# A change to a kernel

A Trainium2 kernel in raw Bass. Each change is traced through the code before it is run; then its result is given, and at the end why.

## The inputs

From the reference program:

~~~python
kernel_name = 'mk_perceiver_d1_seqx_r2_eb7e4a'
~~~

The reference program's inputs, by name, type and shape:

~~~text
x: float32 [8, 64, 512]
ctx_1024: float32 [8, 1601, 512]
L0_xattn_Wq: float32 [512, 512]
L0_xattn_bq: float32 [512]
L0_xattn_Wkv: float32 [512, 1024]
L0_xattn_bkv: float32 [1024]
L0_xattn_Wproj: float32 [512, 512]
L0_xattn_bproj: float32 [512]
L0_attn_WQ: float32 [16, 512, 64]
L0_attn_WK: float32 [16, 512, 64]
L0_attn_WV_down: float32 [16, 512, 64]
L0_attn_WV_up: float32 [16, 64, 512]
L0_ffn_Wg: float32 [512, 8]
L0_ffn_bg: float32 [8]
L0_ffn_W1: float32 [8, 512, 2048]
L0_ffn_b1: float32 [8, 2048]
L0_ffn_W2: float32 [8, 2048, 512]
L0_ffn_b2: float32 [8, 512]
~~~

## The kernel

This version passes the check below. Parts that the changes do not touch are left out, as marked.

~~~python
import math
from contextlib import ExitStack
import concourse.bass as bass
from concourse import mybir
from concourse.alu_op_type import AluOpType as ALU
ACT = mybir.ActivationFunctionType
F32 = mybir.dt.float32
FR = mybir.dt.float32r
BF16 = mybir.dt.bfloat16
I32 = mybir.dt.int32
AX = mybir.AxisListType
def f32(ap):
    return ap.bitcast(F32)
def perceiver_kernel(nc, x_in, ctx_in, Wq, bq, Wkv, bkv, Wproj, bproj,
                     WQ, WK, WVd, WVu, Wg, bg, W1, b1, W2, b2, out):
    B, S, D = x_in.shape
    CK = ctx_in.shape[1]
    P = 128
    T = B * S
    TT = T // P
    KC = D // P
    NH = 16
    HD = D // NH
    NP = NH // 2
    QK_SCALE = HD ** -0.5
    NT = -(-CK // P)
    TAIL = CK - (NT - 1) * P
    assert T == 512 and D == 512 and NT == 13 and 0 < TAIL < P
    CHUNK = [(0, 7), (7, 6)]
    SUBS = [[(0, 4), (4, 3)], [(7, 3), (10, 3)]]
    VALID = [7 * P, 5 * P + TAIL]
# ... lines 32 to 34 left out
    PIECES = [sum(KC + n for _, n in subs) for subs in SUBS]
# ... lines 36 to 48 left out
    with ExitStack() as whole:
        sems = {}
        def sem(name):
            if name not in sems:
                sems[name] = whole.enter_context(nc.semaphore(name))
            return sems[name]
        base = -(-nc.sbuf_base // 64) * 64
        def sb(at, name, shape, dt=F32):
            return nc.alloc_sbuf_tensor_at(name, shape, dt, offset=base + at)
# ... lines 58 to 69 left out
        psS_row = psS[:, :, :].rearrange("p a c -> p (a c)")
        psT = [ps(f"ps_turn{i}", [P, 512]) for i in range(3)]
        psO = ps("ps_out", [P, 512])
        def bank(i):
            return psS[:, i, :] if i < 4 else (psT + [psO])[i - 4][:, :]
        ident = sb(0, "ident", [P, P])
        EARLY, LATE, END = 512, 79520, 212640
        def norm_vector(dve, n, x, xn, tmp, tiles=range(TT), prepare=None, between=None):
            done = sem("ln_step")
            at = [7 * (n - 1)]
            def link(ins):
                at[0] += 1
                ins.then_inc(done, 1)
                dve.wait_ge(done, at[0])
# ... lines 84 to 93 left out
            nc.vector.tensor_scalar(ve[:, g], mv[:, g, 1], EPS, None, ALU.add).then_inc(sem("ln_var"), 1)
# ... lines 95 to 105 left out
            ins.then_inc(sem("ln_done"), 1)
# ... lines 107 to 117 left out
            return last
        P_BANKS = (4, 5)
        C_BANK = 6
# ... lines 121 to 128 stand in the diff
        Wkv_raw = sb(LATE + 4 * KC * 2 * D, "Wkv_raw", [P, KC, 2 * D])
        Ks0 = late("Ks0", [P, NP, WIDE[0]], FR)
        Vs0 = late("Vs0", [P, CHUNK[0][1], NP, P], FR)
# ... lines 132 to 149 left out
        Pr = early("Pr", [P, 2, VALID[0]])
        PT = early("PT", [P, CHUNK[0][1], 2, P], FR)
        U = early("U", [P, NP, P])
        Qs_hi = early("Qs_hi", [P, NP, P], FR)
        Qs_lo = early("Qs_lo", [P, NP, P], FR)
        stat = early("stat", [P, 2, 2, NP])
        BE = B - 1
# ... lines 157 to 167 left out
        top7 = early("top7", [P, NP])
        part7 = early("part7", [P, 2, NP])
        factor7 = early("factor7", [P, 2, NP])
        SLOTS2 = 4
        SH, SD = WQ.shape[0], WQ.shape[2]
        HH = SH // 2
        OLD = BE * S
        slot_at = [LATE, LATE + 16384, LATE + 40960, LATE + 57344]
        W2_hi = [sb(at, f"sW_hi{i}", [P, KC, HH * SD], FR) for i, at in enumerate(slot_at)]
        W2_lo = [sb(at + 8192, f"sW_lo{i}", [P, KC, HH * SD], FR) for i, at in enumerate(slot_at)]
        W2_raw = [sb(at + 8192, f"sW_raw{i}", [P, KC, HH * SD]) for i, at in enumerate(slot_at)]
        x_sum = sb(LATE + 32768, "x_sum", [P, TT, D])
        Wp_lo = sb(LATE + 40960, "Wp_lo", [P, KC, D], FR)
        Wp_raw = sb(LATE + 40960, "Wp_raw", [P, KC, D])
        Wp_hi = sb(LATE + 49152, "Wp_hi", [P, KC, D], FR)
        oT_hi = sb(LATE + 57344, "oT_hi", [P, KC, T], FR)
        oT_lo = sb(LATE + 65536, "oT_lo", [P, KC, T], FR)
        oR = sb(LATE + 73728, "oR", [P, 2, KC, OLD])
        o7 = sb(LATE + 88064, "o7", [P, 2, 2, KC, S])
        X7 = sb(LATE + 92160, "X7", [P, 2, 2 * KC, S])
        small = area(LATE + 96256, LATE + 102400)
        lnt2 = (small("st2", [P, TT, 6]), small("mv2", [P, TT, 2]), small("ve2", [P, TT]),
                small("rt2", [P, TT]), small("rs2", [P, TT]))
        bvc = small("bvc", [P, KC])
        spread7 = small("spread7", [P, 2, P])
# ... lines 193 to 198 stand in the diff
        sdiag = small("sdiag", [P, SG])
        ssum = small("ssum", [P, SG])
        attn = small("attn", [P, HH, TT])
        oA = [sb(LATE + 102400, "oA0", [P, 2, KC, OLD]), sb(LATE + 118784, "oA1", [P, 2, KC, OLD])]
        bpr = sb(LATE + 116736, "bpr", [P, D])
        xn2 = sb(LATE + 102400, "xn2", [P, TT, D])
        Ks, Vs = (Ks0, Ks1), (Vs0, Vs1)
# ... lines 206 to 225 left out
        def turns_before(b, c):
            return b * (2 * TURNS_UNIT) + TURNS_FIRST + c * TURNS_UNIT
# ... lines 228 to 233 left out
        LAST_TURNS = 2 * NP + KC
# ... lines 235 to 237 left out
        def program(block):
# ... lines 239 to 248 left out
            def load_queries(sp, b, half):
                pairs = slice(4 * half, 4 * half + 4)
                for part, dst in enumerate((Qs_hi, Qs_lo)):
                    src = q_dram[part].rearrange("(j h r) t -> h r j t", h=2, r=HD)
                    for h in range(2):
                        for twice in range(2):
                            r0 = 64 * twice + HD * h
                            sp.dma_start(f32(dst[r0:r0 + HD, pairs, S * h:S * (h + 1)]),
                                         src[h][:, pairs, bass.ds(b * S, S)]).then_inc(sem(f"q_in{half}"), 16)
            def store_outputs(sp, b, c):
                sp.wait_ge(sem("o_summed"), pairs_before(b, c) + NP + 1)
                for twice in range(2):
                    for h in range(2):
                        r0 = 64 * twice + HD * h
                        sp.dma_start(o_dram[c][:, r0:r0 + HD, bass.ds(b * S, S)].rearrange("j r t -> r j t"),
                                     U[r0:r0 + HD, :, S * h:S * (h + 1)]).then_inc(sem("u_free"), 16)
# ... lines 265 to 286 left out
                sp.sem_inc(sem("u_free"), 1)
# ... lines 288 to 295 left out
                    sp.wait_ge(sem("s_made"), pairs_before(b, 1) + 4)
# ... lines 297 to 299 left out
                    sp.wait_ge(sem("s_made"), pairs_before(b, 1) + NP)
# ... lines 301 to 321 left out
            def _(act):
# ... lines 323 to 327 left out
                def kv_hi(n, acc, c, piece):
# ... lines 329 to 331 left out
                    act.wait_ge(sem("kv_made"), n + 1)
# ... lines 333 to 337 left out
                    else:
                        M = tile_rows(t0 + i)
# ... lines 340 to 346 left out
                def wkv_hi(half, k):
                    cols = slice(D * half, D * half + D)
# ... lines 349 to 380 left out
                for m in range(KC):
                    act.wait_ge(sem("q_scaled"), m + 1)
                    nc.scalar.copy(q_hi[:, m, :], q_sb[:, m, :]).then_inc(sem("q_hi"), 1)
# ... lines 384 to 389 left out
                act.sem_inc(sem("p_exp"), 1)
                def unit(b, c, turn0, ctx, beside=None):
                    kv0, pair0 = kv_before(b, c), pairs_before(b, c)
                    first = slots_of(1 - c)
                    def probs_hi(i, q):
                        n = turn_of_probs(i, q, ctx)
                        acc = bank(P_BANKS[q])
                        tiles = prob_groups(c)[q]
                        full = [t for t in tiles if tile_rows(CHUNK[c][0] + t) == P]
                        act.wait_ge(sem("turned"), turn0 + n + 1)
                        ins = nc.scalar.copy(PT[:, full[0]:full[-1] + 1, 0, :],
                                             acc[:, 0:P * len(full)].rearrange("p (t r) -> p t r", r=P))
                        if len(full) < len(tiles):
                            ins = nc.scalar.copy(PT[0:TAIL, tiles[-1], 0, :],
                                                 acc[0:TAIL, P * len(full):P * len(tiles)])
                        ins.then_inc(sem("turn_hi"), 1)
                    for i in range(STEPS):
                        if i >= 1:
                            probs_hi(i, 0)
# ... lines 409 to 415 stand in the diff
                            for n in range(first[i], first[i + 1]):
                                kv_hi(kv0 + n, kv_bank(1 - c, n), 1 - c, n)
                                if n == first[i] and i < ctx:
                                    cc, s = (1 - c, 1) if i < KC else (c, 0)
                                    ctx_hi(turn0 + turn_of_ctx(i), bank(C_BANK), cc, s, i % KC)
                        if beside:
                            beside(i)
# ... lines 423 to 431 left out
            def _(dve):
                def ctx_lo(n, acc, c, s, k):
                    valid, _ = sub_cols(c, s)
                    dve.wait_ge(sem("turn_hi"), n + 1)
                    nc.vector.tensor_tensor(cT_lo[s][:, k, 0:valid], acc[:, 0:valid],
                                            f32(cT_hi[s][:, k, 0:valid]), ALU.subtract).then_inc(sem("turn_lo"), 1)
                def kv_lo(n, acc, c, piece):
# ... lines 439 to 455 left out
                    ins.then_inc(sem("kv_lo"), 1)
# ... lines 457 to 460 left out
                def wkv_lo(half, k):
                    cols = slice(D * half, D * half + D)
# ... lines 463 to 498 left out
                for m in range(KC):
                    dve.wait_ge(sem("q_made"), m + 1)
                    nc.vector.tensor_scalar(q_sb[:, m, :], bank(Q_BANKS[m]), bqc[:, m:m + 1], QK_SCALE,
                                            ALU.add, ALU.mult).then_inc(sem("q_scaled"), 1)
                for m in range(KC):
                    dve.wait_ge(sem("q_hi"), m + 1)
                    nc.vector.tensor_tensor(q_lo[:, m, :], q_sb[:, m, :], f32(q_hi[:, m, :]), ALU.subtract) \
                        .then_inc(sem("q_split"), 1)
                for k in range(KC):
                    first_kv_lo(8 + k)
                    first_ctx_lo(3 * KC + k, 1, 0, k)
                for n in range(12, KV_FIRST):
# ... lines 511 to 519 stand in the diff
                        tiles = prob_groups(c)[q]
                        full = [t for t in tiles if tile_rows(CHUNK[c][0] + t) == P]
                        dve.wait_ge(sem("turn_hi"), turn0 + n + 1)
                        ins = nc.vector.tensor_tensor(PT[:, full[0]:full[-1] + 1, 1, :],
                                                      acc[:, 0:P * len(full)].rearrange("p (t r) -> p t r", r=P),
                                                      f32(PT[:, full[0]:full[-1] + 1, 0, :]), ALU.subtract)
                        if len(full) < len(tiles):
                            ins = nc.vector.tensor_tensor(PT[0:TAIL, tiles[-1], 1, :],
                                                          acc[0:TAIL, P * len(full):P * len(tiles)],
# ... lines 529 to 541 stand in the diff
                                if n == first[i] and i < ctx:
                                    cc, s = (1 - c, 1) if i < KC else (c, 0)
# ... lines 544 to 551 stand in the diff
                            beside(i)
                    if c == 1 and not beside:
                        dve.wait_ge(sem("p_exp"), pair0 + NP + 1)
                        nc.vector.tensor_copy(stats[:, bass.ds(b, 1), :, :, :].rearrange("p b x c j -> p (b x c j)"),
                                              stat[:, :, :, :].rearrange("p x c j -> p (x c j)")) \
                            .then_inc(sem("stats_kept"), 1)
                        dve.wait_ge(sem("stats_kept"), b + 1)
                with dve.Fori(0, BE) as b:
# ... lines 560 to 566 stand in the diff
            @block.tensor
            def _(pe):
                def turn_ctx(n, acc, b, c, s, k):
# ... lines 570 to 573 left out
                    for i in range(tiles):
                        M = tile_rows(t0 + i)
# ... lines 576 to 579 left out
                def make_kv(acc, c, piece):
                    kind, s, i = piece_of(c, piece)
                    t0, _ = SUBS[c][s]
                    if kind == "K":
                        _, wide = sub_cols(c, s)
                        cols = slice(i * P, (i + 1) * P)
# ... lines 586 to 588 left out
                    else:
                        M = tile_rows(t0 + i)
                        rows = slice(i * P, i * P + M)
# ... lines 592 to 594 left out
                    ins.then_inc(sem("kv_made"), 1)
# ... lines 596 to 609 left out
                        pe.wait_ge(sem("ln_done"), 1)
# ... lines 611 to 623 left out
                ins.then_inc(sem("kv_made"), 1)
                for n in range(1, 8):
                    if n >= 3:
                        pe.wait_ge(sem("kv_lo"), n - 2 if n < 7 else n - 1)
# ... lines 628 to 641 left out
                for m in range(KC):
# ... lines 643 to 647 left out
                    cols = slice(m * P, (m + 1) * P)
# ... lines 649 to 651 left out
                for n in range(8, KV_FIRST):
                    pe.wait_ge(sem("kv_lo"), n - 1)
# ... lines 654 to 656 left out
                pe.wait_ge(sem("q_scaled"), KC)
                def unit(b, c, turn0, ctx, beside=None):
# ... lines 659 to 673 stand in the diff
                            pe.wait_ge(sem("p_exp"), pair0 + i + 1)
                        pe.wait_ge(sem("turn_lo"), turn0 + (q - 1 if i == 1 else turn_of_probs(i - 1, q, ctx) + 1))
# ... lines 676 to 682 left out
                    def outputs(i):
                        if i == 1:
                            pe.wait_ge(sem("kv_lo"), kv0)
                        pe.wait_ge(sem("turn_lo"), turn0 + turn_of_probs(i, 1, ctx) + 1)
                        pe.wait_ge(sem("o_summed"), pair0 + i)
                        for t in range(CHUNK[c][1]):
                            M = tile_rows(CHUNK[c][0] + t)
                            ins = nc.tensor.matmul(psO_heads, Vs[c][0:M, t, i - 1, :],
                                                   PT[0:M, t, :, :].rearrange("p a r -> p (a r)"),
# ... lines 692 to 702 stand in the diff
                                if n in (0, KC + SUBS[1 - c][0][1]):
                                    pe.wait_ge(sem("turn_lo"), turn0 + (turn_of_ctx(KC - 1) + 1 if n else 0))
                                make_kv(kv_bank(1 - c, n), 1 - c, n)
                                if n == first[i] and i < ctx:
# ... lines 707 to 754 left out
            before = use - (8 if use < USE_T[1] else 4)
            return before if before >= 0 else None
# ... lines 757 to 768 stand in the diff
            if kind == "U":
                rows = WVu[heads].rearrange("n d e -> (n d) e")
            for k in range(KC):
                if kind == "U":
                    ins = sp.dma_start(W2_raw[w % SLOTS2][:, k, :], rows[k * P:(k + 1) * P, :])
                else:
                    W = {"Q": WQ, "K": WK, "V": WVd}[kind]
                    ins = sp.dma_start(W2_raw[w % SLOTS2][:, k, :].rearrange("p (n d) -> p n d", d=SD),
                                       W[heads, k * P:(k + 1) * P, :].rearrange("n p d -> p n d"))
                ins.then_inc(sem(f"sw_in{w % SLOTS2}"), 16)
# ... lines 779 to 784 stand in the diff
                    for part in range(2):
# ... lines 786 to 798 stand in the diff
            sp.wait_ge(sem("kv_made"), KV_LAST + KC + SUBS[1][0][1])
            load_old_outputs(0)
            sp.wait_ge(sem("f_turned"), 1)
            for c in range(2):
# ... lines 803 to 811 stand in the diff
                    for h in range(2):
                        r0 = 64 * jj + HD * h
                        src = r_dram[c, h].rearrange("(m jj) t -> jj m t", jj=2)[jj][:, 0:OLD]
# ... lines 815 to 837 stand in the diff
                                        base=0, pattern=[[0, 2], [1, SD]], channel_multiplier=-1) \
                    .then_inc(sem("masks_ready"), 1)
                nc.gpsimd.affine_select(out=diag[rows, :], in_=diag[rows, :], compare_op=ALU.not_equal, fill=1.0,
                                        base=0, pattern=[[1, SD]], channel_multiplier=-1) \
                    .then_inc(sem("masks_ready"), 1)
                for jj in range(2):
# ... lines 844 to 854 stand in the diff
                for c in range(2):
                    nc.gpsimd.tensor_tensor(oA[c][:, 0, m, :], oA[c][:, 0, m, :], oR[:, c, m, :], ALU.mult) \
                        .then_inc(sem("o_scaled"), 1)
                pool.wait_ge(sem("o_scaled"), 2 * m + 2)
                nc.gpsimd.tensor_tensor(oA[0][:, 0, m, :], oA[0][:, 0, m, :], oA[1][:, 0, m, :], ALU.add) \
                    .then_inc(sem("o_joined"), 1)
        def scalar_factors(act, i):
            if i == 1:
                act.wait_ge(sem("f_shifted"), 1)
                nc.scalar.activation(part_f[:, :, :, :], part_f[:, :, :, :], ACT.Exp).then_inc(sem("f_exp"), 1)
            elif i == 5:
                act.wait_ge(sem("f_made"), 1)
                nc.scalar.copy(factorT[:, :], bank(C_BANK)[:, 0:P]).then_inc(sem("f_turned"), 1)
        def scalar_old_hi(act, m):
            act.wait_ge(sem("bv_in"), 16)
            act.wait_ge(sem("o_joined"), m + 1)
# ... lines 871 to 892 stand in the diff
            norm_scalar(act, 2, lnt2, FIRST_TILES)
            turned_hi(0)
# ... lines 895 to 899 left out
            nc.scalar.copy(x2T_hi[:, :, LAST], psS[:, :, LAST]).then_inc(sem("x2_hi"), 1)
        def vector_factors(dve, i):
            if i == 0:
# ... lines 903 to 905 left out
                nc.vector.tensor_tensor(part_f[:, :, :, :], top[:, :, :].unsqueeze(2).broadcast_to([P, BE, 2, NP]),
                                        stats[:, :, 0, :, :], ALU.subtract).then_inc(sem("f_shifted"), 1)
            elif i == 2:
# ... lines 909 to 915 left out
                nc.vector.reciprocal(whole_s[:, :, :], whole_s[:, :, :]).then_inc(sem("f_step"), 1)
                dve.wait_ge(sem("f_step"), 4)
                dve.wait_ge(sem("f_zeroed"), 1)
                for c in range(2):
                    nc.vector.tensor_tensor(
                        factor[:, NP * B * c:NP * B * (c + 1)].rearrange("p (j b) -> p b j", b=B)[:, 0:BE, :],
                        part_f[:, :, c, :], whole_s[:, :, :], ALU.mult).then_inc(sem("factors"), 1)
        def vector_old_lo(dve, m):
            dve.wait_ge(sem("oT_hi"), m + 1)
            nc.vector.scalar_tensor_tensor(out=oT_lo[:, m, 0:OLD], in0=oA[0][:, 0, m, :], scalar=bvc[:, m:m + 1],
# ... lines 926 to 989 stand in the diff
            dve.wait_ge(sem("x_1"), TT)
            norm_vector(dve, 3, x_sum, xn2, lnt2, LAST_TILE)
            for k in range(KC):
                dve.wait_ge(sem("x2_hi"), k + 1)
                nc.vector.tensor_tensor(x2T_lo[:, k, FIRST], bank(X_BANKS[k])[:, FIRST], f32(x2T_hi[:, k, FIRST]),
                                        ALU.subtract).then_inc(sem("x2_lo"), 1)
            dve.wait_ge(sem("x2_hi"), KC + 1)
            nc.vector.tensor_tensor(x2T_lo[:, :, LAST], psS[:, :, LAST], f32(x2T_hi[:, :, LAST]),
                                    ALU.subtract).then_inc(sem("x2_lo"), 1)
            dve.wait_ge(sem("ln_done"), 3)
            nc.vector.tensor_tensor(x_sum[:, :, :], x_sum[:, :, :], xn2[:, :, :], ALU.add) \
                .then_inc(sem("x_doubled"), 1)
        def tensor_factors(pe, i):
            if i == 5:
                pe.wait_ge(sem("factors"), 2)
                pe.wait_ge(sem("turn_lo"), turns_before(BE, 0) + turn_of_ctx(KC - 1) + 1)
                nc.tensor.matmul(bank(C_BANK)[:, 0:P], factor[:, :], ident[:, :],
                                 is_transpose=True, start=True, stop=True).then_inc(sem("f_made"), 1)
        def project(pe, t, ms):
            cols = slice(t * P, (t + 1) * P)
            for m in ms:
                if t == 0:
                    pe.wait_ge(sem("oT_lo"), m + 1)
                nc.tensor.matmul(bank(O_BANKS[t]), oT_hi[:, m, cols], Wp_hi[:, m, :], start=(m == 0), stop=False)
                nc.tensor.matmul(bank(O_BANKS[t]), oT_hi[:, m, cols], Wp_lo[:, m, :], start=False, stop=False)
                ins = nc.tensor.matmul(bank(O_BANKS[t]), oT_lo[:, m, cols], Wp_hi[:, m, :], start=False,
# ... lines 1016 to 1042 stand in the diff
                for t in FIRST_TILES:
                    ins = nc.tensor.matmul(bank(X_BANKS[k])[:, t * P:(t + 1) * P], xn2[:, t, k * P:(k + 1) * P],
                                           ident[:, :], is_transpose=True, start=True, stop=True)
                ins.then_inc(sem("x2_turned"), 1)
            pe.wait_ge(sem("ln_done"), 3)
# ... lines 1048 to 1052 left out
        def sync_heads(sp):
            sp.wait_ge(sem("proj_made"), TT)
# ... lines 1055 to 1059 left out
            sp.wait_ge(sem("zeros_set"), 1)
            for rows_of in (sorted_x, sorted_out):
                sp.dma_start(rows_of.rearrange("(r p) d -> p r d", p=P),
                             zeros[:, :].unsqueeze(1).broadcast_to([P, ROWS, D])).then_inc(sem("sorted_zeroed"), 16)
        def pool_heads(pool):
            def split_lo(w):
                pool.wait_ge(sem("sw_hi"), w + 1)
                nc.gpsimd.tensor_tensor(W2_lo[w % SLOTS2][:, :, :], W2_raw[w % SLOTS2][:, :, :],
                                        f32(W2_hi[w % SLOTS2][:, :, :]), ALU.subtract).then_inc(sem("sw_lo"), 1)
            def diagonal(half):
                pool.wait_ge(sem("s_masked"), half + 1)
                nc.gpsimd.tensor_tensor(on_diag, SC[:, :, :], diag[:, :].unsqueeze(1).broadcast_to([P, SG, SD]),
# ... lines 1072 to 1080 stand in the diff
            pool.wait_ge(sem("x_doubled"), 1)
            diagonal(0)
            split_lo(6)
            split_lo(7)
            diagonal(1)
        def scalar_heads(act):
            def q_hi_of(half, j):
                use = USE_Q[half] + j
                act.wait_ge(sem("b_made"), use + 1)
                nc.scalar.copy(QT_hi[:, j, :], use_bank(use)).then_inc(sem("b_hi"), 1)
            def k_hi_of(half, j):
                use = USE_K[half] + j
                act.wait_ge(sem("b_made"), use + 1)
                nc.scalar.copy(KT_hi[:, j, :], use_bank(use)).then_inc(sem("b_hi"), 1)
            def v_hi_of(half, j):
                use = USE_T[half] + j
                act.wait_ge(sem("b_made"), use + 1)
                nc.scalar.copy(vT_hi[half][:, j, :], use_bank(use)).then_inc(sem("b_hi"), 1)
            def exp_scores(half):
                act.wait_ge(sem("s_shifted"), 2 * half + 1)
                nc.scalar.activation(SE[:, :, :], SE[:, :, :], ACT.Exp).then_inc(sem("s_exp"), 1)
            def exp_diagonal(half):
                act.wait_ge(sem("s_shifted"), 2 * half + 2)
                nc.scalar.activation(sdiag[:, :], sdiag[:, :], ACT.Exp).then_inc(sem("s_exp"), 1)
# ... lines 1105 to 1129 left out
        def vector_heads(dve):
            step = [0]
            def link(ins):
                step[0] += 1
                ins.then_inc(sem("soft_step"), 1)
                dve.wait_ge(sem("soft_step"), step[0])
# ... lines 1136 to 1147 left out
            def scores_of(half, i):
# ... lines 1149 to 1153 left out
                for h in range(2):
                    rows = slice(64 * h, 64 * h + 64)
# ... lines 1156 to 1190 left out
            dve.wait_ge(sem("masks_ready"), 8)
# ... lines 1192 to 1223 left out
        def tensor_heads(pe):
# ... lines 1225 to 1230 left out
                pe.wait_ge(sem("sw_lo"), w + 1)
                return w % SLOTS2
            def columns(kind, half, use0):
                at = slot_ready(UNITS2.index((kind, half)))
                for j in range(HP):
                    cols = slice(j * P, (j + 1) * P)
# ... lines 1237 to 1239 left out
            def values(half):
                at = slot_ready(UNITS2.index(("V", half)))
                for t in range(TT):
                    cols = slice(t * P, (t + 1) * P)
# ... lines 1244 to 1246 left out
            def score_banks(half, i):
# ... lines 1248 to 1253 left out
                for r in range(2):
                    keys = slice((2 * w + r) * P, (2 * w + r + 1) * P)
                    at = slice(2 * P * r, 2 * P * (r + 1))
                    for n, (K, Q) in enumerate(((KT_hi, QT_hi), (KT_hi, QT_lo), (KT_lo, QT_hi))):
                        for h in range(2):
                            rows = slice(64 * h, 64 * h + 64)
# ... lines 1260 to 1271 left out
            def up(half, t):
                at = slot_ready(UNITS2.index(("U", half)))
                cols = slice(t * P, (t + 1) * P)
# ... lines 1275 to 1304 left out
        NE, _, H = W1.shape
# ... lines 1306 to 1351 left out
        before = gating("before", [P, P], BF16)
# ... lines 1353 to 1356 left out
        earlier = gating("earlier", [P, NE, NE])
# ... lines 1358 to 1474 left out
            nc.gpsimd.memset(before[:, :], 1.0).then_inc(sem("masks_set"), 1)
            nc.gpsimd.memset(ones[:, :], 1.0).then_inc(sem("masks_set"), 1)
            pool.wait_ge(sem("masks_set"), 5)
# ... lines 1478 to 1579 left out
        def vector_experts(dve):
# ... lines 1581 to 1607 left out
            step = [0]
            def link(ins):
                step[0] += 1
                ins.then_inc(sem("gate_step"), 1)
                dve.wait_ge(sem("gate_step"), step[0])
# ... lines 1613 to 1720 left out
        def tensor_experts(pe):
# ... lines 1722 to 1726 left out
            pe.wait_ge(sem("ln_done"), 4)
# ... lines 1728 to 1732 left out
            pe.wait_ge(sem("ln_done"), 5)
# ... lines 1734 to 1775 left out
            def tile(e, t, change):
                def layer1(q):
                    v = UNIT_OF[("1", q)]
                    pe.wait_ge(sem("wu_lo_done"), e * UNITS + v + 1)
                    cols = slice(q * 512, (q + 1) * 512)
# ... lines 1781 to 1849 left out
~~~

## The check

Each version is built for the chip and then run in the instruction-level simulator with its race detector on. The run must end, and the outputs must be finite and agree with the reference within bounds. A version can fail by a data race, a semaphore race, a deadlock, NaN or inf, wrong values, a read of memory that it has not written, or a refusal by the build. The simulator fills memory that was never written with NaN and refuses most reads of bytes that still belong to an earlier tile.

## Change 1, to the kernel above

~~~diff
--- before.py
+++ after.py
@@ -121,8 +121,8 @@
         Q_BANKS = (0, 1, 7, 0)
         psO_heads = bank(7)[:, 0:2 * P]
         S_AT = [512 - h for h in HALF]
-        def S_cols(c, k0, k1):
-            return psS_row[:, S_AT[c] + k0:S_AT[c] + k1]
+        def S_cols(c, k0, k1, buf=0):
+            return psS_row[:, 1024 * buf + S_AT[c] + k0:1024 * buf + S_AT[c] + k1]
         late = area(LATE, END)
         Wkv_hi = late("Wkv_hi", [P, KC, 2 * D], FR)
         Wkv_lo = late("Wkv_lo", [P, KC, 2 * D], FR)
@@ -193,6 +193,7 @@
         small = area(LATE + 98304, LATE + 102400)
         triu = small("triu", [P, 2, SD])
         diag = small("diag", [P, SD])
+        sel7 = sb(LATE + 98304 + 768, "sel7", [P, 2, 2, P])
         zeros = small("zeros", [P, D])
         SG = HH * TT
         smax = small("smax", [P, SG])
@@ -409,7 +410,7 @@
                             probs_hi(i, 1)
                         if i < NP:
                             act.wait_ge(sem("s_max"), pair0 + i + 1)
-                            nc.scalar.activation(Pr[:, i % 2, 0:VALID[c]], S_cols(c, 0, VALID[c]), ACT.Exp,
+                            nc.scalar.activation(Pr[:, i % 2, 0:VALID[c]], S_cols(c, 0, VALID[c], 0 if ctx else i % 2), ACT.Exp,
                                                  bias=stat[:, 0, c, i:i + 1], accum_out=stat[:, 1, c, i:i + 1]) \
                                 .then_inc(sem("p_exp"), 1)
                         if ctx:
@@ -511,9 +512,13 @@
                     first_kv_lo(n)
                 dve.wait_ge(sem("q_out"), 32)
                 dve.sem_inc(sem("o_summed"), 1)
-                def unit(b, c, turn0, ctx, beside=None):
+                def unit(b, c, turn0, ctx, beside=None, begin=None, between=None):
                     kv0, pair0 = kv_before(b, c), pairs_before(b, c)
                     first = slots_of(1 - c)
+                    def largest(i):
+                        dve.wait_ge(sem("s_made"), pair0 + i + 1)
+                        nc.vector.tensor_reduce(stat[:, 0, c, i:i + 1], S_cols(c, 0, VALID[c], 0 if ctx else i % 2),
+                                                AX.X, ALU.max, negate=True).then_inc(sem("s_max"), 1)
                     def probs_lo(i, q):
                         n = turn_of_probs(i, q, ctx)
                         acc = bank(P_BANKS[q])
@@ -529,13 +534,20 @@
                                                           f32(PT[0:TAIL, tiles[-1], 0, :]), ALU.subtract)
                         ins.then_inc(sem("turn_lo"), 1)
                     for i in range(STEPS):
-                        if i < NP:
-                            dve.wait_ge(sem("s_made"), pair0 + i + 1)
-                            nc.vector.tensor_reduce(stat[:, 0, c, i:i + 1], S_cols(c, 0, VALID[c]), AX.X, ALU.max,
-                                                    negate=True).then_inc(sem("s_max"), 1)
+                        if ctx and i < NP:
+                            largest(i)
+                        elif i == 0:
+                            largest(0)
+                            largest(1)
+                        if begin:
+                            begin(i)
                         if i >= 1:
                             probs_lo(i, 0)
                             probs_lo(i, 1)
+                        if not ctx and 1 <= i < NP - 1:
+                            largest(i + 1)
+                        if between:
+                            between(i)
                         if ctx:
                             for n in range(first[i], first[i + 1]):
                                 kv_lo(kv0 + n, kv_bank(1 - c, n), 1 - c, n)
@@ -544,8 +556,10 @@
                                     ctx_lo(turn0 + turn_of_ctx(i), bank(C_BANK), cc, s, i % KC)
                         if i >= 1:
                             dve.wait_ge(sem("o_made"), pair0 + i)
-                            if i == 1:
-                                dve.wait_ge(sem("u_free"), b * 128 + (128 if beside else 64) * c + 1)
+                            if i == 1 and ctx:
+                                dve.wait_ge(sem("u_free"), b * 128 + 64 * c + 1)
+                            elif i == 1:
+                                dve.wait_ge(sem("o7_turned"), 1)
                             nc.vector.tensor_reduce(U[:, i - 1, :], psO_heads.rearrange("p (a r) -> p r a", a=2),
                                                     AX.X, ALU.add).then_inc(sem("o_summed"), 1)
                         if beside:
@@ -560,7 +574,8 @@
                     unit(b, 0, turns_before(b, 0), 2 * KC)
                     unit(b, 1, turns_before(b, 1), 2 * KC)
                 unit(BE, 0, turns_before(BE, 0), KC, beside=lambda i: vector_factors(dve, i))
-                unit(BE, 1, turns_before(BE, 0) + LAST_TURNS, 0, beside=lambda i: vector_beside(dve, i))
+                unit(BE, 1, turns_before(BE, 0) + LAST_TURNS, 0, beside=lambda i: vector_beside(dve, i),
+                     begin=lambda i: vector_begin(dve, i), between=lambda i: vector_between(dve, i))
                 vector_seam(dve)
                 vector_heads(dve)
                 vector_experts(dve)
@@ -659,15 +674,17 @@
                     kv0, pair0 = kv_before(b, c), pairs_before(b, c)
                     first = slots_of(1 - c)
                     def scores(i):
-                        pe.wait_ge(sem("p_exp"), pair0 + i + 1)
+                        pe.wait_ge(sem("p_exp"), pair0 + (i + 1 if ctx else max(i, 1)))
                         if i == 0:
                             pe.wait_ge(sem("kv_lo"), kv0 - SUBS[c][1][1])
+                        elif i == 1 and not ctx:
+                            pe.wait_ge(sem("kv_lo"), kv0)
                         if c == 0 and i % 4 == 0:
                             pe.wait_ge(sem(f"q_in{i // 4}"), b * 128 + 128)
                         for part, Q in enumerate((Qs_hi, Qs_lo)):
                             for k0, k1 in ((0, HALF[c]), (HALF[c], WIDE[c])):
-                                ins = nc.tensor.matmul(S_cols(c, k0, k1), Q[:, i, :], Ks[c][:, i, k0:k1],
-                                                       start=(part == 0), stop=(part == 1))
+                                ins = nc.tensor.matmul(S_cols(c, k0, k1, 0 if ctx else i % 2), Q[:, i, :],
+                                                       Ks[c][:, i, k0:k1], start=(part == 0), stop=(part == 1))
                         ins.then_inc(sem("s_made"), 1)
                     def turn_probs(i, q):
                         if q == 0:
@@ -692,11 +709,16 @@
                                                    start=(t == 0), stop=(t == CHUNK[c][1] - 1))
                         ins.then_inc(sem("o_made"), 1)
                     for i in range(STEPS):
-                        if i < NP:
+                        if ctx and i < NP:
                             scores(i)
+                        elif i == 0:
+                            scores(0)
+                            scores(1)
                         if i >= 1:
                             turn_probs(i, 0)
                             turn_probs(i, 1)
+                        if not ctx and 1 <= i < NP - 1:
+                            scores(i + 1)
                         if ctx:
                             for n in range(first[i], first[i + 1]):
                                 pe.wait_ge(sem("kv_lo"), kv0 + (n if n == 5 and PIECES[1 - c] == 15 else n - 1))
@@ -757,12 +779,14 @@
         KV_LAST = kv_before(BE, 0)
         PAIRS_0, PAIRS_1 = pairs_before(BE, 0), pairs_before(BE, 1)
         P_EXP_ALL = PAIRS_1 + NP + 1
-        O_BANKS = (2, 3, 6, 0)
+        O_BANKS = (6, 1, 7, 3)
+        O7_BANKS = (6, 2)
         X_BANKS = (4, 5, 6, 7)
         FIRST_TILES, LAST_TILE = range(0, TT - 1), range(TT - 1, TT)
         FIRST, LAST = slice(0, T - P), slice(T - P, T)
         NEW = slice(OLD, T)
-        spread_bank = bank(7).rearrange("p (c m t) -> p c m t", c=2, m=KC)
+        SPREAD_BANK = 0
+        spread_bank = bank(SPREAD_BANK).rearrange("p (c m t) -> p c m t", c=2, m=KC)
         def load_head_weights(sp, w):
             kind, half = UNITS2[w]
             heads = slice(HH * half, HH * half + HH)
@@ -779,6 +803,8 @@
         def head_weights_hi(act, w):
             act.wait_ge(sem(f"sw_in{w % SLOTS2}"), 64 * (w // SLOTS2 + 1))
             nc.scalar.copy(W2_hi[w % SLOTS2][:, :, :], W2_raw[w % SLOTS2][:, :, :]).then_inc(sem("sw_hi"), 1)
+        def o7_bank(c):
+            return bank(O7_BANKS[c])[:, 0:KC * S].rearrange("p (m t) -> p m t", m=KC)
         def sync_seam(sp):
             def load_old_outputs(c):
                 for jj in range(2):
@@ -786,13 +812,6 @@
                         src = o_dram[c].rearrange("(m jj) r t -> jj r m t", jj=2)[jj]
                         sp.dma_start(oA[c][64 * jj:64 * jj + 64, part, :, :], src[64 * part:64 * part + 64, :, 0:OLD]) \
                             .then_inc(sem(f"oA_in{c}"), 16)
-            def move_new_outputs(c):
-                for jj in range(2):
-                    for part in range(2):
-                        for h in range(2):
-                            r0, from0 = 64 * jj + HD * h, 64 * part + HD * h
-                            sp.dma_start(o7[r0:r0 + HD, c, part, :, :],
-                                         U[from0:from0 + HD, jj:NP:2, S * h:S * (h + 1)]).then_inc(sem("u_free"), 16)
             sp.wait_ge(sem("u_free"), 128 * BE + 1)
             sp.wait_ge(sem("turned"), turns_before(BE, 0) + turn_of_ctx(KC - 1) + 1)
             load_old_outputs(1)
@@ -803,9 +822,10 @@
                 sp.dma_start(r_dram[c].rearrange("h j (b t) -> (j b) h t", t=S),
                              factorT[64 * c:64 * c + 64, :].rearrange("p (h t) -> p h t", h=2)) \
                     .then_inc(sem("r_out"), 16)
+            sp.wait_ge(sem("kv_made"), KV_LAST + PIECES[1])
+            load_head_weights(sp, 0)
             sp.wait_ge(sem("o_summed"), PAIRS_0 + NP + 1)
-            sp.wait_ge(sem("kv_made"), KV_LAST + PIECES[1])
-            move_new_outputs(0)
+            sp.dma_start(Wp_raw[:, :, :], Wproj.rearrange("(k p) n -> p k n", p=P)).then_inc(sem("wp_in"), 16)
             sp.wait_ge(sem("r_out"), 32)
             for c in range(2):
                 for jj in range(2):
@@ -815,23 +835,29 @@
                         sp.dma_start(oR[r0:r0 + HD, c, :, :], src.partition_broadcast(HD)).then_inc(sem("oR_in"), 16)
             sp.dma_start(bvc[:, :], bkv[D:2 * D].rearrange("(m p) -> p m", p=P),
                          allow_slow_non_contiguous=True).then_inc(sem("bv_in"), 16)
-            sp.dma_start(Wp_raw[:, :, :], Wproj.rearrange("(k p) n -> p k n", p=P)).then_inc(sem("wp_in"), 16)
             sp.dma_start(x_sum[:, :, :], x_rows).then_inc(sem("x_again"), 16)
             sp.wait_ge(sem("oA_in0"), 64)
             sp.dma_start(bpr[:, :], bproj.partition_broadcast(P)).then_inc(sem("bp_in"), 16)
-            load_head_weights(sp, 0)
             load_head_weights(sp, 1)
-            sp.wait_ge(sem("o_summed"), PAIRS_1 + NP + 1)
-            move_new_outputs(1)
         def pool_seam(pool):
+            for c in (1, 0):
+                pool.wait_ge(sem(f"oA_in{c}"), 64)
+                for m in range(KC):
+                    nc.gpsimd.tensor_tensor(oA[c][:, 0, m, :], oA[c][:, 0, m, :], oA[c][:, 1, m, :], ALU.add) \
+                        .then_inc(sem("o_added"), 1)
             pool.wait_ge(sem("kv_made"), KV_LAST + PIECES[1])
-            pool.wait_ge(sem("o_summed"), PAIRS_0 + NP + 1)
+            nc.gpsimd.memset(sel7[:, :, :, :], 0.0).then_inc(sem("masks_set"), 1)
             nc.gpsimd.memset(triu[:, :, :], 1.0).then_inc(sem("masks_set"), 1)
-            nc.gpsimd.memset(zeros[:, :], 0.0).then_inc(sem("zeros_set"), 1)
             nc.gpsimd.memset(diag[:, :], 0.0).then_inc(sem("masks_set"), 1)
             nc.gpsimd.memset(spread7[:, :, :], 0.0).then_inc(sem("masks_set"), 1)
-            pool.wait_ge(sem("masks_set"), 3)
-            pool.wait_ge(sem("zeros_set"), 1)
+            pool.wait_ge(sem("masks_set"), 4)
+            for part in range(2):
+                for h in range(2):
+                    rows = slice(64 * part + HD * h, 64 * part + HD * (h + 1))
+                    for jj in range(2):
+                        cols = slice(64 * jj + HD * h, 64 * jj + HD * (h + 1))
+                        nc.gpsimd.tensor_copy(sel7[rows, jj, h, cols], ident[rows, rows]).then_inc(sem("sel_ready"), 1)
+            pool.wait_ge(sem("sel_ready"), 8)
             for h in range(2):
                 rows = slice(64 * h, 64 * h + 64)
                 nc.gpsimd.affine_select(out=triu[rows, :, :], in_=triu[rows, :, :], compare_op=ALU.is_ge, fill=0.0,
@@ -844,11 +870,12 @@
                     cols = slice(64 * jj + HD * h, 64 * jj + HD * (h + 1))
                     nc.gpsimd.memset(spread7[rows, jj, cols], 1.0).then_inc(sem("masks_ready"), 1)
             pool.wait_ge(sem("masks_ready"), 8)
-            for c in (1, 0):
-                pool.wait_ge(sem(f"oA_in{c}"), 64)
-                for m in range(KC):
-                    nc.gpsimd.tensor_tensor(oA[c][:, 0, m, :], oA[c][:, 0, m, :], oA[c][:, 1, m, :], ALU.add) \
-                        .then_inc(sem("o_added"), 1)
+            pool.wait_ge(sem("sw_hi"), 1)
+            nc.gpsimd.tensor_tensor(W2_lo[0][:, :, :], W2_raw[0][:, :, :], f32(W2_hi[0][:, :, :]), ALU.subtract) \
+                .then_inc(sem("sw_lo"), 1)
+            pool.wait_ge(sem("wp_hi"), 1)
+            nc.gpsimd.tensor_tensor(Wp_lo[:, :, :], Wp_raw[:, :, :], f32(Wp_hi[:, :, :]), ALU.subtract) \
+                .then_inc(sem("wp_lo"), 1)
             pool.wait_ge(sem("oR_in"), 128)
             for m in range(KC):
                 pool.wait_ge(sem("o_added"), KC + m + 1)
@@ -871,22 +898,26 @@
             nc.scalar.activation(oT_hi[:, m, 0:OLD], oA[0][:, 0, m, :], ACT.Identity, bias=bvc[:, m:m + 1]) \
                 .then_inc(sem("oT_hi"), 1)
         def scalar_beside(act, i):
-            if i == 3:
+            if i == 0:
+                act.wait_ge(sem("o7_turned"), 1)
+                nc.scalar.copy(o7[:, 0, 0, :, :], o7_bank(0)).then_inc(sem("o7_in"), 1)
+            elif i == 1:
+                head_weights_hi(act, 0)
+            elif i == 2:
                 act.wait_ge(sem("wp_in"), 16)
                 nc.scalar.copy(Wp_hi[:, :, :], Wp_raw[:, :, :]).then_inc(sem("wp_hi"), 1)
-            elif i in (4, 5):
-                scalar_old_hi(act, 2 * (i - 4))
-                scalar_old_hi(act, 2 * (i - 4) + 1)
-            elif i == 6:
-                head_weights_hi(act, 0)
-            elif i == 7:
-                act.wait_ge(sem("shifted7"), 1)
-                nc.scalar.activation(part7[:, :, :], part7[:, :, :], ACT.Exp).then_inc(sem("exp7"), 1)
-            elif i == 8:
-                head_weights_hi(act, 1)
+            elif i in (6, 7, 8):
+                if i == 7:
+                    act.wait_ge(sem("shifted7"), 1)
+                    nc.scalar.activation(part7[:, :, :], part7[:, :, :], ACT.Exp).then_inc(sem("exp7"), 1)
+                scalar_old_hi(act, i - 6)
         def scalar_seam(act):
+            act.wait_ge(sem("o7_turned"), 2)
+            nc.scalar.copy(o7[:, 1, 0, :, :], o7_bank(1)).then_inc(sem("o7_in"), 1)
+            scalar_old_hi(act, 3)
             act.wait_ge(sem("joined7"), 1)
-            nc.scalar.copy(oT_hi[:, :, NEW], o7[:, 0, 1, :, :]).then_inc(sem("oT_hi"), 1)
+            nc.scalar.copy(oT_hi[:, :, NEW], o7[:, 0, 1, :, :]).then_inc(sem("new_hi"), 1)
+            head_weights_hi(act, 1)
             def turned_hi(k):
                 act.wait_ge(sem("x2_turned"), k + 1)
                 nc.scalar.copy(x2T_hi[:, k, FIRST], bank(X_BANKS[k])[:, FIRST]).then_inc(sem("x2_hi"), 1)
@@ -926,64 +957,69 @@
                                            in1=f32(oT_hi[:, m, 0:OLD]), op0=ALU.add, op1=ALU.subtract) \
                 .then_inc(sem("oT_lo"), 1)
         def vector_beside(dve, i):
-            if i == 3:
-                dve.wait_ge(sem("wp_hi"), 1)
-                nc.vector.tensor_tensor(Wp_lo[:, :, :], Wp_raw[:, :, :], f32(Wp_hi[:, :, :]), ALU.subtract) \
-                    .then_inc(sem("wp_lo"), 1)
-            elif i in (4, 5):
-                vector_old_lo(dve, 2 * (i - 4))
-                vector_old_lo(dve, 2 * (i - 4) + 1)
-            elif i == 6:
-                dve.wait_ge(sem("x_again"), 16)
-                dve.wait_ge(sem("bp_in"), 16)
-                nc.vector.tensor_tensor(x_sum[:, :, :], x_sum[:, :, :],
-                                        bpr[:, :].unsqueeze(1).broadcast_to([P, TT, D]), ALU.add) \
-                    .then_inc(sem("x_base"), 1)
-            elif i == 7:
+            if i == 6:
                 dve.wait_ge(sem("s_max"), P_EXP_ALL - 1)
                 nc.vector.tensor_tensor(top7[:, :], stat[:, 0, 0, :], stat[:, 0, 1, :], ALU.min) \
                     .then_inc(sem("step7"), 1)
                 dve.wait_ge(sem("step7"), 1)
                 nc.vector.tensor_tensor(part7[:, :, :], top7[:, :].unsqueeze(1).broadcast_to([P, 2, NP]),
                                         stat[:, 0, :, :], ALU.subtract).then_inc(sem("shifted7"), 1)
-        def vector_seam(dve):
-            step = [1]
-            def link(ins):
-                step[0] += 1
-                ins.then_inc(sem("step7"), 1)
-                dve.wait_ge(sem("step7"), step[0])
-            def first_sum(t):
-                dve.wait_ge(sem("proj_made"), t + 1)
-                nc.vector.tensor_tensor(x_sum[:, t, :], x_sum[:, t, :], bank(O_BANKS[t]), ALU.add) \
-                    .then_inc(sem("x_1"), 1)
+            elif i == 7:
+                vector_old_lo(dve, 0)
+        def vector_begin(dve, i):
+            if i < NP:
+                return
             dve.wait_ge(sem("exp7"), 1)
             dve.wait_ge(sem("p_exp"), P_EXP_ALL)
-            link(nc.vector.tensor_tensor(factor7[:, :, :], part7[:, :, :], stat[:, 1, :, :], ALU.mult))
-            link(nc.vector.tensor_tensor(top7[:, :], factor7[:, 0, :], factor7[:, 1, :], ALU.add))
-            link(nc.vector.reciprocal(top7[:, :], top7[:, :]))
-            link(nc.vector.tensor_tensor(factor7[:, :, :], part7[:, :, :],
-                                         top7[:, :].unsqueeze(1).broadcast_to([P, 2, NP]), ALU.mult))
+            for n, ins in enumerate((
+                    lambda: nc.vector.tensor_tensor(factor7[:, :, :], part7[:, :, :], stat[:, 1, :, :], ALU.mult),
+                    lambda: nc.vector.tensor_tensor(top7[:, :], factor7[:, 0, :], factor7[:, 1, :], ALU.add),
+                    lambda: nc.vector.reciprocal(top7[:, :], top7[:, :]),
+                    lambda: nc.vector.tensor_tensor(factor7[:, :, :], part7[:, :, :],
+                                                    top7[:, :].unsqueeze(1).broadcast_to([P, 2, NP]), ALU.mult))):
+                ins().then_inc(sem("step7"), 1)
+                dve.wait_ge(sem("step7"), 2 + n)
+        def vector_between(dve, i):
+            if i < NP:
+                return
             dve.wait_ge(sem("masks_ready"), 8)
             for jj in range(2):
                 of = factor7[:, :, :].rearrange("p c (m jj) -> p (c m) jj", jj=2)[:, :, jj:jj + 1]
                 nc.vector.tensor_tensor(X7[:, jj, :, :], of.broadcast_to([P, 2 * KC, S]),
                                         diag[:, :].unsqueeze(1).broadcast_to([P, 2 * KC, S]), ALU.mult) \
                     .then_inc(sem("x7"), 1)
-            dve.wait_ge(sem("x_base"), 1)
-            first_sum(0)
-            first_sum(1)
-            dve.wait_ge(sem("u_free"), 128 * B + 128 + 1)
-            link(nc.vector.tensor_tensor(o7[:, :, 0, :, :], o7[:, :, 0, :, :], o7[:, :, 1, :, :], ALU.add))
+        def vector_seam(dve):
+            def link(ins):
+                step[0] += 1
+                ins.then_inc(sem("step7"), 1)
+                dve.wait_ge(sem("step7"), step[0])
+            step = [5]
+            def first_sum(t):
+                dve.wait_ge(sem("proj_made"), t + 1)
+                nc.vector.tensor_tensor(x_sum[:, t, :], x_sum[:, t, :], bank(O_BANKS[t]), ALU.add) \
+                    .then_inc(sem("x_1"), 1)
+            vector_old_lo(dve, 1)
+            dve.wait_ge(sem("o7_in"), 2)
             dve.wait_ge(sem("spread7"), 1)
             link(nc.vector.tensor_tensor(o7[:, :, 0, :, :], o7[:, :, 0, :, :], spread_bank, ALU.mult))
             for m in range(KC):
                 ins = nc.vector.scalar_tensor_tensor(out=o7[:, 0, 1, m, :], in0=o7[:, 0, 0, m, :], scalar=bvc[:, m:m + 1],
                                                      in1=o7[:, 1, 0, m, :], op0=ALU.add, op1=ALU.add)
             ins.then_inc(sem("joined7"), 1)
+            vector_old_lo(dve, 2)
+            vector_old_lo(dve, 3)
+            dve.wait_ge(sem("new_hi"), 1)
+            nc.vector.tensor_tensor(oT_lo[:, :, NEW], o7[:, 0, 1, :, :], f32(oT_hi[:, :, NEW]), ALU.subtract) \
+                .then_inc(sem("new_lo"), 1)
+            dve.wait_ge(sem("x_again"), 16)
+            dve.wait_ge(sem("bp_in"), 16)
+            nc.vector.tensor_tensor(x_sum[:, :, :], x_sum[:, :, :],
+                                    bpr[:, :].unsqueeze(1).broadcast_to([P, TT, D]), ALU.add) \
+                .then_inc(sem("x_base"), 1)
+            dve.wait_ge(sem("x_base"), 1)
+            first_sum(0)
+            first_sum(1)
             first_sum(2)
-            dve.wait_ge(sem("oT_hi"), KC + 1)
-            nc.vector.tensor_tensor(oT_lo[:, :, NEW], o7[:, 0, 1, :, :], f32(oT_hi[:, :, NEW]), ALU.subtract) \
-                .then_inc(sem("oT_lo"), 1)
             dve.wait_ge(sem("x_1"), TT - 1)
             norm_vector(dve, 2, x_sum, xn2, lnt2, FIRST_TILES)
             first_sum(TT - 1)
@@ -1016,27 +1052,37 @@
                                        stop=(m == KC - 1))
             if ms[-1] == KC - 1:
                 ins.then_inc(sem("proj_made"), 1)
+        def new_outputs(pe, c, ms):
+            for jj in range(2):
+                for h in range(2):
+                    ins = nc.tensor.matmul(o7_bank(c)[:, ms, :], sel7[:, jj, h, :],
+                                           U[:, jj:NP:2, S * h:S * (h + 1)][:, ms, :],
+                                           start=(jj + h == 0), stop=(jj + h == 2))
+            return ins
         def tensor_beside(pe, i):
-            if i == 6:
-                pe.wait_ge(sem("wp_lo"), 1)
-                project(pe, 0, (0, 1))
-            elif i == 7:
-                project(pe, 0, (2, 3))
+            if i == 0:
+                pe.wait_ge(sem("f_turned"), 1)
+                pe.wait_ge(sem("sel_ready"), 8)
+                pe.wait_ge(sem("o_summed"), PAIRS_0 + NP + 1)
+                new_outputs(pe, 0, slice(0, KC)).then_inc(sem("o7_turned"), 1)
             elif i == 8:
-                project(pe, 1, (0, 1))
+                pe.wait_ge(sem("o_summed"), PAIRS_1 + NP - 1)
+                new_outputs(pe, 1, slice(0, KC - 1))
         def tensor_seam(pe):
-            project(pe, 1, (2, 3))
-            pe.wait_ge(sem("f_turned"), 1)
-            project(pe, 2, range(KC))
-            pe.wait_ge(sem("o_summed"), PAIRS_1 + NP + 1)
             pe.wait_ge(sem("masks_ready"), 8)
             for jj in range(2):
                 pe.wait_ge(sem("x7"), jj + 1)
-                ins = nc.tensor.matmul(bank(7), spread7[:, jj, :],
+                ins = nc.tensor.matmul(bank(SPREAD_BANK), spread7[:, jj, :],
                                        X7[:, jj, :, :].rearrange("p a t -> p (a t)"), start=(jj == 0), stop=(jj == 1))
             ins.then_inc(sem("spread7"), 1)
-            pe.wait_ge(sem("p_exp"), P_EXP_ALL)
-            pe.wait_ge(sem("oT_lo"), KC + 1)
+            pe.wait_ge(sem("o_summed"), PAIRS_1 + NP + 1)
+            new_outputs(pe, 1, slice(KC - 1, KC)).then_inc(sem("o7_turned"), 1)
+            pe.wait_ge(sem("o7_in"), 1)
+            pe.wait_ge(sem("wp_lo"), 1)
+            project(pe, 0, range(KC))
+            project(pe, 1, range(KC))
+            project(pe, 2, range(KC))
+            pe.wait_ge(sem("new_lo"), 1)
             project(pe, TT - 1, range(KC))
             pe.wait_ge(sem("ln_done"), 2)
             for k in range(KC):
@@ -1072,9 +1118,10 @@
                                         ALU.mult).then_inc(sem("s_diag"), 1)
             pool.wait_ge(sem("o_scaled"), 2 * KC)
             pool.wait_ge(sem("o_joined"), KC)
-            split_lo(0)
+            pool.wait_ge(sem("o7_turned"), 2)
+            nc.gpsimd.memset(zeros[:, :], 0.0).then_inc(sem("zeros_set"), 1)
+            pool.wait_ge(sem("ln_done"), 2)
             split_lo(1)
-            pool.wait_ge(sem("ln_done"), 2)
             pool.wait_ge(sem("sw_lo"), 2)
             for w in range(2, 6):
                 split_lo(w)
~~~

### Trace

1. Diff order.
- `S_cols` gains `buf`, a 1024-column offset: banks 0-1 or 2-3.
- `sel7`, [P,2,2,128] F32, at LATE+99072.
- ACT exp, DVE `largest` and PE `scores` alternate S buffers in the `ctx == 0` unit. Scores and maxima run one pair ahead.
- DVE gains `begin`/`between`; the `u_free` wait at i==1 becomes `o7_turned` in the last unit.
- `O_BANKS`=(6,1,7,3), `O7_BANKS`=(6,2), `SPREAD_BANK`=0.
- SP loses `move_new_outputs`; `load_head_weights(0)` and the Wp load move earlier.
- Pool: oA adds come first, then `sel7`, the masks, the W2_lo[0] and Wp_lo splits; `zeros` moves to `pool_heads`.
- ACT, DVE and PE seam work is reordered, with new semaphores `sel_ready`, `o7_turned`, `o7_in`, `new_hi`, `new_lo`.

2. Sizes: `rearrange("p (c m t)")` over 512 columns with KC=4 gives S=64, so B=8, OLD=448, and SD=64. HD=32, NP=8. S buffer 1 runs from 1024+S_AT within psS's 2048 columns, with each half in its own bank as in buffer 0.

3. Do two score buffers overwrite live data? `p_exp` starts at 1. scores(0) and scores(1) wait for pair0+1, meaning all earlier units' exps. scores(2) waits pair0+2, so exp(0) is done; scores(7) waits pair0+7, so exps 0..5 are done and buffer 1 (pair 5) is free. Banks 2-3 are the ones left for K/V pieces; `pe.wait_ge(sem("kv_lo"), kv0)` before scores(1) requires every K/V piece to be split, and the split reads the bank. Both loops issue 0,1 at i=0 and i+1 for i=1..6, so eight scores and eight maxima. ACT keeps its order, and exp(i) follows probs_hi(i), so Pr's two halves are reused as before.

4. Can look-ahead deadlock? At i PE needs exps 0..i-1 for turn_probs(i), the same as scores(i+1). DVE largest(i+1) sits after probs_lo(i), which needs ACT's probs_hi(i); that precedes exp(i). exp(i) needs largest(i), issued one trip before. The order advances.

5. `new_outputs(0)`: PE at i=0 waits `f_turned`, `sel_ready` 8 and `o_summed` PAIRS_0+9. `f_turned` comes from ACT in the previous unit and guards bank 6. `sel_ready` comes from Pool, which waits `oA_in1`, `oA_in0` and `kv_made`; SP issues those loads from previous-unit events only. No cycle. DVE at i=1 waits `o7_turned` 1 before rewriting U, replacing the removed `u_free` wait; the ctx branch gives 128b+64c+1, as before for every unit that takes it.

6. Mathematics: the removed DMAs put U[64part+32h+r, jj+2m, 64h+t] at row 64jj+32h+r, and DVE then summed the parts. `sel7[rows, jj, h, cols]` holds identity blocks from those rows to those columns, so the four matmuls sum both parts and add zero elsewhere. The start/stop flags hit (0,0) and (1,1) only. All of U is written, and `sel7` is zeroed first with a wait on `masks_set` 4. Partition starts are 0/32/64/96, and Pool touches SBUF alone.

7. `new_outputs(1)` at i=8: `o_summed` PAIRS_1+7 means six sums, j=0..5, which is m=0..2. Bank 2 held scores(7); turn_probs(8) waited for all eight exps. The later m=3 group starts again in bank 2: by the Trainium skill's PSUM page a start clears written bits and not data, and the first group is finished. ACT reads after `o7_turned` 2.

8. Is `sel7` over another live tile? triu 512 + diag 256 = 768 bytes, so `sel7` occupies exactly the 2048 bytes of `zeros`. The memset of `zeros` now follows `pool.wait_ge(sem("o7_turned"), 2)`, after the last matmul reading `sel7`. `sync_heads` still waits `zeros_set`.

9. Removed `o_summed` wait before Pool's memsets: Ks0 begins at LATE+32768 and with Vs0 (28672 bytes each) ends near LATE+90112, below the small area at 96256. The next bytes are in left-out allocations; a split context of 12288 bytes would end exactly at 102400, and the retained `kv_made` wait ends that use. The early weight load goes over Wkv at LATE+8192, also after all `kv_made`. Wp_raw (in Ks0) still waits `o_summed`; x_sum and oR follow it on SP.

10. `masks_set` counts: formerly triu, diag, spread7 made 3, and `before` and `ones` made 5, matching `wait_ge(sem("masks_set"), 5)`. Now four come first, so 5 is met after `before`, with `ones` still running. Is that a fault? The increments all come from Pool's queue, and `before` is the earlier of the two. A Pool edit of `before` is still covered; an access of `ones` relying on this wait alone would not be. The lines after it are left out, so this stays a risk, not a finding.

11. Last DVE trip: vector_begin(8) waits `exp7` and `p_exp`; ACT's exp7 at i=7 needs `shifted7` from DVE at i=6, after largest(7). step7 runs 1, then 2..5, and the seam starts from 5. X7 follows `masks_ready` 8. PE spreads into bank 0, free because all exps are done.

12. Seam order. ACT: o7[1] copy, old_hi(3), `joined7`, new_hi. DVE: old_lo(1), o7_in 2, spread7, joined7, old_lo(2), old_lo(3), new_lo. old_lo(3) needs the fourth `oT_hi`, which ACT issues before waiting `joined7`. Pool's `o_joined` needs only `sw_hi` 1 (ACT i=1), `wp_hi` (i=2) and SP loads, so ACT's old_hi(0..2) at i=6..8 do not block a producer.

13. Projection banks: 6 after `o7_in` 1 (ACT's in-order first copy), 7 after the last `o_summed`, 1 and 3 after all exps. Tiles 0-2 cover columns 0..383, all old; tile 3 waits `new_lo`. x2 transposes into banks 4-7 wait `ln_done` 2, after first_sum(0..2). The in-place Wp_lo split waits `wp_hi`; `split_lo(1)` and the later splits keep `sw_lo` counting in order.

14. Weighing: no printed line shows a race, a cycle or a changed value. The riskiest new access is the aliasing of `sel7` with `zeros`, closed by the `o7_turned` 2 wait; the loosened `masks_set` count is the residual doubt, and would show as a race on `ones`. The forecast is that the version should pass.

Verdict before the run: it passes the check (chance of passing: 75 in 100).

### Result

The version passed the check.

## Why change 1 passed

A near version failed with a data race:

~~~text
RaceCondition: Serialization hazard (Pool instruction with Q7 core 0 reading SBUF partitions 32-47 then Pool instruction with Q7 core 2 reading SBUF partitions 32-47): the earlier instruction is Pool instruction #26 and engine Pool is only synchronized with Pool instructions through #22 when the current instruction issues; two Q7 cores both reading, or both writing, the same 16 SBUF partitions at the same time can corrupt data and hang the Pool engine (seen on trn2 hardware). Make the Pool engine wait for the earlier instruction's completion before it issues the current one.
Earlier instruction:
[cut]
~~~

From that version to this one:

~~~diff
--- before.py
+++ after.py
@@ -858,4 +858,5 @@
                         cols = slice(64 * jj + HD * h, 64 * jj + HD * (h + 1))
                         nc.gpsimd.tensor_copy(sel7[rows, jj, h, cols], ident[rows, rows]).then_inc(sem("sel_ready"), 1)
+            pool.wait_ge(sem("sel_ready"), 8)
             for h in range(2):
                 rows = slice(64 * h, 64 * h + 64)
~~~

The place most easily broken is the seam between the new `sel7` copies and the mask loop on Pool. The copies read `ident[rows, rows]` with `rows` starting at 0, 32, 64 and 96. Pool's Q7 cores are counted from an operand's start partition, so in a copy starting at 32, core 0 reads partitions 32-47. The following `affine_select` on `triu[rows, :, :]` starts at 0 and spans 64 rows, so there core 2 reads partitions 32-47.

The message gives the deciding rule: two cores both reading the same 16 partitions at once can corrupt data and hang Pool. That the buffers differ does not help. The Trainium skill's GPSIMD page adds that consecutive Pool instructions are no barrier between cores.

`pool.wait_ge(sem("sel_ready"), 8)` before the loop closes this: two parts, two `h` and two `jj` make exactly eight increments. The near version lacked only that line. Its message names #26 with Pool synchronized through #22. Likely #22 is the last memset covered by `masks_set` 4, which makes #26 the fourth copy (`part` 0, `h` 1, `jj` 1), starting at 32. The later instruction is likely the first `affine_select`; the message prints neither name. PE's own `sel_ready` wait does not order Pool. The pass itself shows nothing about a chip, where this version was not run.

The trace in hindsight. The trace missed the real danger. Step 6 noted "Partition starts are 0/32/64/96" but tested only operand legality and never how Pool's cores overlap with the next instruction; the Pool-side `sel_ready` wait is not mentioned, and step 14 ranked the `sel7`/`zeros` aliasing first.

False words: step 4, "issued one trip before": `largest(0)` is issued in trip 0, the same trip as exp(0). Step 12, "needs only": Pool's queue also waits `kv_made` at `KV_LAST + PIECES[1]` before `o_joined`.

Step 10's doubt about `masks_set` 5 produced no checker failure in this run; the lines that follow that wait are left out. Step 3's K/V banks and step 9's 12288 bytes rested on left-out lines or a guess.

To carry over. When Pool instructions with different start partitions are placed next to each other, count the Q7 cores from each operand's start, and look for a completion wait wherever different cores read, or write, the same 16 partitions, even in unrelated buffers.
